# A change to a kernel

A Trainium2 kernel in raw Bass. Each change is traced through the code before it is run; then its result is given, and at the end why.

## The inputs

From the reference program:

~~~python
kernel_name = 'mk_sandwich_d2_jaxref_r8_2b9d07'
~~~

The reference program's inputs, by name, type and shape:

~~~text
L0_attn_x: float32 [2, 2048, 128]
L0_attn_W_qkv: float32 [384, 128]
L0_attn_b_qkv: float32 [384]
L0_ffn_router_w: float32 [8, 128]
L0_ffn_w_fc: float32 [8, 512, 128]
L0_ffn_w_proj: float32 [8, 128, 512]
L0_ffn_shared_fc: float32 [512, 128]
L0_ffn_shared_proj: float32 [128, 512]
L1_attn_W_q: float32 [128, 128]
L1_attn_b_q: float32 [128]
L1_attn_W_k: float32 [128, 128]
L1_attn_b_k: float32 [128]
L1_attn_W_v: float32 [128, 128]
L1_attn_b_v: float32 [128]
L1_attn_W_a: float32 [128, 128]
L1_attn_b_a: float32 [128]
L1_ffn_wqkv: float32 [2, 128, 1536]
L1_ffn_q_scale: float32 [2, 64]
L1_ffn_k_scale: float32 [2, 64]
L1_ffn_wo: float32 [2, 512, 128]
L1_ffn_ln_g: float32 [2, 128]
L1_ffn_ln_b: float32 [2, 128]
L1_ffn_w1: float32 [2, 128, 682]
L1_ffn_b1: float32 [2, 682]
L1_ffn_w2: float32 [2, 341, 128]
L1_ffn_b2: float32 [2, 128]
~~~

## The kernel

This version passes the check below. Parts that the changes do not touch are left out, as marked.

~~~python
from contextlib import ExitStack
import numpy as np
import concourse.bass as bass
from concourse import mybir
ALU = mybir.AluOpType
ACT = mybir.ActivationFunctionType
F32 = mybir.dt.float32
BF16 = mybir.dt.bfloat16
AX = mybir.AxisListType.X
P = 128
B, N = 2, 2048
G = 512
# ... lines 13 to 17 left out
H, DH, W = 8, 64, 64
INNER = H * DH
NM = INNER // P
DEPTH = 2
# ... lines 22 to 27 left out
def constants():
    i = np.arange(P)
# ... lines 30 to 35 stand in the diff
    c["kdecay"] = (ALPHA ** (P - 1.0 - i)).astype(np.float32)[:, None]
    c["causal"] = (d >= 0).astype(np.float32)
    c["pair_ones"] = np.kron(np.eye(2), np.ones((DH, DH))).astype(np.float32)
    c["rank"] = np.broadcast_to(E - np.arange(E, dtype=np.float32), (P, NC, E)).copy()
# ... lines 40 to 42 left out
    before = np.where(k >= q, 0.0, NEG)
# ... lines 44 to 46 left out
    c["band"] = np.stack([np.tile(first, (1, 4)), np.tile(rest, (1, 4))], 1).astype(np.float32)
    half = np.arange(0, DH, 2, dtype=np.float32)
    inv = (1.0 / np.float32(10000.0) ** (half / np.float32(DH))).astype(np.float32)
    t = np.arange(N, dtype=np.float32)
    fr = (t[:, None] * inv[None, :]).astype(np.float32)
# ... lines 52 to 58 left out
    c["rot"] = np.stack([lay(cos * sc, False), lay(sin * sc, True), lay(cos / sc, False), lay(sin / sc, True)], 1).astype(np.float32)
    return c
def sandwich_kernel(nc, a, out):
    with ExitStack() as ctx:
        def sb(name, shape, dt=F32):
            return ctx.enter_context(nc.sbuf_tensor(name, shape, dt))
# ... lines 65 to 71 left out
        bank = [[ctx.enter_context(nc.psum_tensor(f"bank{b}{i}", [P, G], F32)) for i in range(4)] for b in range(B)]
        x = sb("x", [P, B, N])
# ... lines 74 to 79 stand in the diff
        eps = sb("eps", [P, 1])
        cen = {w: sb(f"{w}_cen", [P, B, G]) for w in ("pre", "post")}
        sq = {w: sb(f"{w}_sq", [P, B, G]) for w in ("pre", "post")}
        xn = {w: sb(f"{w}_xn", [P, B, G]) for w in ("pre", "post")}
        br = sb("br", [P, B, G])
# ... lines 85 to 88 left out
        mem = sb("mem", [P, M_END + NC * G + NIT * G // 2])
        arena = mem[:, 0:M_STORE]
# ... lines 91 to 120 stand in the diff
        wfc = arena[:, 0:NE * FF]
        wpj = arena[:, NE * FF:2 * NE * FF].rearrange("p (e f d) -> p e f d", e=NE, f=NF)
        router = sb("router", [P, E])
        rank = sb("rank", [P, NC, E])
# ... lines 125 to 131 left out
        vec = sb("vec", [P, DEPTH, 13])
        pair_ones = sb("pair_ones", [P, P])
        eps6 = sb("eps6", [P, 1])
        ten_ln2 = sb("ten_ln2", [P, 1])
        zero = sb("zero", [P, 1])
        causal = sb("causal", [P, P])
        w_g = sb("w_g", [P, 4 * P])
# ... lines 139 to 145 stand in the diff
            def _(sp):
                for b in range(B):
                    sp.dma_start(x[:, b, :], a["xT"][:, b * N:(b + 1) * N]).then_inc(s_x, 16)
                for t, name in loads0:
# ... lines 150 to 156 left out
                sp.wait_ge(s_loaded, 16 * (len(loads0) + 6))
# ... lines 158 to 162 left out
                sp.dma_start(vec[:, :, :], a["vec"]).then_inc(s_layers, 16)
                sp.dma_start(pair_ones[:, :], a["pair_ones"]).then_inc(s_layers, 16)
            @block.vector
            def _(dve):
# ... lines 167 to 170 left out
                dve.wait_ge(s_loaded, 16 * (len(loads0) + 6))
                nc.vector.tensor_copy(ident_bf[:, :], ident[:, :]).then_inc(s_set, 1)
                nc.vector.tensor_scalar(nb_gate[:, :], b_g[:, 2:3], -1.0, None, ALU.mult).then_inc(s_set, 1)
        S = sems("lin", ln_names("pre") + " qk kv qkT qg kvb kw scores dstate probs state o " + ln_names("post") + " done")
# ... lines 175 to 181 left out
        def tok(it):
            return bass.ds(it * G, G)
        if STAGES >= 1:
            with nc.Block() as block:
                @block.tensor
                def _(pe):
# ... lines 188 to 196 stand in the diff
                            nc.tensor.matmul(bank[b][3][:, :], w_a[:, P:2 * P], xn["pre"][:, b, :], start=True, stop=True
                                             ).then_inc(S["qk"][b], 1)
                            for c in range(NC):
                                mm = nc.tensor.matmul(bank[b][c // 2][:, (c % 2) * 2 * P:(c % 2 + 1) * 2 * P],
                                                      xn["pre"][:, b, c * P:(c + 1) * P], w_a[:, P:3 * P], start=True, stop=True)
# ... lines 202 to 214 left out
                        for b in range(B):
# ... lines 216 to 218 left out
                            for c in range(NC):
                                cs = slice(c * P, (c + 1) * P)
                                nc.tensor.matmul(bank[b][0][:, cs], kv[:, b, c, P:2 * P], pr[:, b, c, :], start=True, stop=False)
# ... lines 222 to 228 stand in the diff
                def _(dve):
                    for b in range(B):
                        nc.vector.memset(st[:, b, NC, :], 0.0).then_inc(S["done"][b], 1)
                        dve.wait_ge(S["done"][b], 1)
# ... lines 233 to 241 stand in the diff
                                nc.vector.tensor_tensor(kv[:, b, 2 * j:2 * j + 2, :],
# ... lines 243 to 245 left out
                        for b in range(B):
                            dve.wait_ge(S["scores"][b], n)
                            nc.vector.tensor_tensor(pr[:, b, :, :], bank[b][2][:, :].rearrange("p (c w) -> p c w", c=NC),
                                                    over_chunks(decay), ALU.mult).then_inc(S["probs"][b], 1)
                            dve.wait_ge(S["dstate"][b], n)
                            nc.vector.tensor_copy(st[:, b, 0, :], st[:, b, NC, :]).then_inc(S["state"][b], 1)
                            for c in range(NC):
                                dve.wait_ge(S["state"][b], it * 5 + 1 + c)
                                nc.vector.scalar_tensor_tensor(st[:, b, c + 1, :], st[:, b, c, :], float(ALPHA ** P),
# ... lines 255 to 273 stand in the diff
                            nc.scalar.activation(kT[:, b, :], bank[b][3][:, :], ACT.Identity, bias=b_qk[:, 1:2]).then_inc(S["qkT"][b], 1)
                        for b in range(B):
                            act.wait_ge(S["kvb"][b], 2 * n)
                            nc.scalar.activation(kw[:, b, :, :], kv[:, b, :, 0:P], ACT.Copy, scale=kdecay[:, 0:1]).then_inc(S["kw"][b], 1)
                        for b in range(B):
# ... lines 279 to 285 stand in the diff
                def _(pool):
                    for b in range(B):
                        nc.gpsimd.sem_inc(S["pre_in"][b], NIT)
                    with pool.Fori(0, NIT) as it:
                        n = it + 1
                        for b in range(B):
                            pool.wait_ge(S["qkT"][b], 2 * n)
                            nc.gpsimd.tensor_tensor(qg[:, b, :].rearrange("p (c w) -> p c w", c=NC),
                                                    qT[:, b, :].rearrange("p (c w) -> p c w", c=NC), over_chunks(qdecay),
                                                    ALU.mult).then_inc(S["qg"][b], 1)
                        for b in range(B):
                            pool.wait_ge(S["post_out"][b], n)
                            nc.gpsimd.tensor_tensor(x[:, b, tok(it)], x[:, b, tok(it)], xn["post"][:, b, :], ALU.add).then_inc(S["done"][b], 1)
        release(S)
        S = sems("moe", ln_names("pre") + " logits sub expd comb route fc relu hid proj acc accT " + ln_names("post") + " done")
# ... lines 301 to 307 left out
        if STAGES >= 2:
            with nc.Block() as block:
                @block.tensor
                def _(pe):
                    pe.wait_ge(s_moe, 32)
# ... lines 313 to 319 stand in the diff
                            pe.wait_ge(S["pre_out"][b], n)
                            for c in range(NC):
                                mm = nc.tensor.matmul(bank[b][3][:, c * E:(c + 1) * E], xn["pre"][:, b, c * P:(c + 1) * P],
                                                      router[:, :], start=True, stop=True)
                            mm.then_inc(S["logits"][b], 1)
                        for k, e in enumerate(ORDER):
                            for b in range(B):
                                for j in range(NF):
                                    if k or j >= 2:
                                        pe.wait_ge(S["relu"][b], it * NE * NF + k * NF + j - 1)
                                    nc.tensor.matmul(bank[b][j % 2][:, :], wfc[:, e * FF + j * P:e * FF + (j + 1) * P],
                                                     xn["pre"][:, b, :], start=True, stop=True).then_inc(S["fc"][b], 1)
# ... lines 332 to 340 left out
                        for b in range(B):
                            pe.wait_ge(S["acc"][b], it * NE + NE)
                            for c in range(NC):
# ... lines 344 to 350 stand in the diff
                def _(dve):
                    def route(b, it):
# ... lines 353 to 359 left out
                        def pick(prob, m, eq, t, k, hot):
                            step(nc.vector.tensor_reduce(rs[:, b, m, :], rt[:, b, prob], AX, ALU.max))
                            step(nc.vector.tensor_tensor(rt[:, b, eq], rt[:, b, prob], spread(m), ALU.is_equal))
                            step(nc.vector.tensor_tensor(rt[:, b, t], rt[:, b, eq], rank[:, :, :], ALU.mult))
# ... lines 364 to 368 left out
                        nc.vector.tensor_tensor(rt[:, b, 0], logits, spread(0), ALU.subtract).then_inc(S["sub"][b], 1)
# ... lines 370 to 372 left out
                        step(nc.vector.tensor_tensor(rt[:, b, 2], rt[:, b, 1], spread(2), ALU.mult))
                        pick(2, 3, 3, 3, 4, 4)
                        step(nc.vector.scalar_tensor_tensor(rt[:, b, 5], rt[:, b, 4], -2.0, rt[:, b, 2], ALU.mult, ALU.add))
# ... lines 376 to 380 left out
                        step(nc.vector.tensor_tensor(rt[:, b, 5], rt[:, b, 3], rt[:, b, 2], ALU.mult))
                        step(nc.vector.tensor_tensor(rt[:, b, 6], rt[:, b, 5], spread(7), ALU.mult))
                        assert done[0] == ROUTE, done[0]
# ... lines 384 to 392 stand in the diff
                                    dve.wait_ge(S["relu"][b], it * NE * NF + k * NF + j + 1)
                                    if k and j == 0:
                                        dve.wait_ge(S["proj"][b], it * NE + k)
                                    nc.vector.tensor_tensor(hid[:, b, j, :], relu[:, b, j, :], relu[:, b, j, :], ALU.mult
                                                            ).then_inc(S["hid"][b], 1)
                            for b in range(B):
# ... lines 399 to 407 left out
                                else:
                                    for c in range(NC):
                                        ins = nc.vector.scalar_tensor_tensor(acc[:, b, c, :], y[:, c * P:(c + 1) * P],
                                                                             rt[:, b, 6, c, e:e + 1], acc[:, b, c, :],
# ... lines 412 to 428 stand in the diff
                            for b in range(B):
# ... lines 430 to 438 left out
                        for b in range(B):
# ... lines 440 to 446 stand in the diff
                def _(pool):
# ... lines 448 to 450 left out
                    with pool.Fori(0, NIT) as it:
                        for b in range(B):
                            pool.wait_ge(S["post_out"][b], it + 1)
                            nc.gpsimd.tensor_tensor(x[:, b, tok(it)], x[:, b, tok(it)], xn["post"][:, b, :], ALU.add).then_inc(S["done"][b], 1)
        release(S)
        S = sems("gate", ln_names("pre") + " proj qk expd plus A la v done")
# ... lines 457 to 460 left out
        if STAGES >= 3:
            with nc.Block() as block:
                @block.tensor
                def _(pe):
# ... lines 465 to 471 stand in the diff
                            pe.wait_ge(S["pre_out"][b], n)
                            for j, to in enumerate((2, 3, 0)):
                                nc.tensor.matmul(bank[b][to][:, :], w_g[:, j * P:(j + 1) * P], xn["pre"][:, b, :],
                                                 start=True, stop=True)
                            for c in range(NC):
                                mm = nc.tensor.matmul(bank[b][1][:, c * P:(c + 1) * P], xn["pre"][:, b, c * P:(c + 1) * P],
# ... lines 478 to 482 left out
                def _(dve):
# ... lines 484 to 492 stand in the diff
                                                    bank[b][1][:, :].rearrange("p (c w) -> p c w", c=NC),
                                                    over_chunks(b_v), ALU.add).then_inc(S["v"][b], 1)
                        for b in range(B):
                            dve.wait_ge(S["expd"][b], n)
                            nc.vector.tensor_scalar(br[:, b, :], br[:, b, :], 1.0, None, ALU.add).then_inc(S["plus"][b], 1)
                            dve.wait_ge(S["plus"][b], n)
                            nc.vector.reciprocal(xn["post"][:, b, :], br[:, b, :]).then_inc(S["A"][b], 1)
                @block.scalar
                def _(act):
                    nc.scalar.preload_act_table_set(LN_EXP)
# ... lines 503 to 509 stand in the diff
                            act.wait_ge(S["proj"][b], n)
                            nc.scalar.activation(br[:, b, :], bank[b][0][:, :], ACT.Exp, bias=nb_gate[:, 0:1], scale=-1.0).then_inc(S["expd"][b], 1)
                            nc.scalar.activation(qs_[:, b, tok(it)], bank[b][2][:, :], ACT.Relu, bias=b_g[:, 0:1]).then_inc(S["qk"][b], 1)
                            nc.scalar.activation(ks_[:, b, tok(it)], bank[b][3][:, :], ACT.Relu, bias=b_g[:, 1:2]).then_inc(S["qk"][b], 1)
                        for b in range(B):
                            act.wait_ge(S["A"][b], n)
                            nc.scalar.activation(la[:, b, tok(it)], xn["post"][:, b, :], ACT.Ln, bias=eps6[:, :]).then_inc(S["la"][b], 1)
# ... lines 517 to 521 left out
        S = sems("gla", "sum eL wk vone wkt wktok scores dstate probs state nd plus rec init " + ln_names("post") + " done")
# ... lines 523 to 528 left out
        if STAGES >= 3:
            with nc.Block() as block:
                @block.tensor
                def _(pe):
                    pe.wait_ge(S["init"][1], 1)
                    with pe.Fori(0, NIT) as it:
# ... lines 535 to 551 left out
                        for b in range(B):
                            pe.wait_ge(S["probs"][b], n)
                            pe.wait_ge(S["state"][b], 5 * n)
                            for half, values in ((0, None), (1, ones)):
                                for c in range(NC):
                                    cs = slice(c * P, (c + 1) * P)
                                    v = vone[:, b, c, 0:P] if values is None else values
                                    nc.tensor.matmul(bank[b][half][:, cs], v, pr3[:, b, c, :], start=True, stop=False)
                                    mm = nc.tensor.matmul(bank[b][half][:, cs], st3[:, b, c, half * P:(half + 1) * P],
# ... lines 561 to 567 stand in the diff
                def _(dve):
                    for b in range(B):
# ... lines 570 to 572 left out
                    with dve.Fori(0, NIT) as it:
                        n = it + 1
                        for b in range(B):
                            dve.wait_ge(S["eL"][b], n)
                            nc.vector.tensor_tensor(wkb[:, b, :], ks_[:, b, tok(it)], cen["pre"][:, b, :], ALU.mult).then_inc(S["wk"][b], 1)
                        for b in range(B):
                            dve.wait_ge(S["scores"][b], n)
                            nc.vector.tensor_tensor(pr3[:, b, :, :], bank[b][1][:, :].rearrange("p (c w) -> p c w", c=NC),
                                                    over_chunks(causal), ALU.mult).then_inc(S["probs"][b], 1)
# ... lines 582 to 589 left out
                        for b in range(B):
                            dve.wait_ge(S["nd"][b], n)
                            nc.vector.tensor_scalar(xn["pre"][:, b, :], bank[b][1][:, :], 1e-6, None, ALU.add).then_inc(S["plus"][b], 1)
                            dve.wait_ge(S["plus"][b], n)
                            nc.vector.reciprocal(sq["pre"][:, b, :], xn["pre"][:, b, :]).then_inc(S["rec"][b], 1)
# ... lines 595 to 604 stand in the diff
                    for b in range(B):
                        act.wait_ge(S["sum"][b], 1)
                    with act.Fori(0, NIT) as it:
                        n = it + 1
                        for b in range(B):
                            nc.scalar.activation(cen["pre"][:, b, :], la[:, b, tok(it)], ACT.Exp).then_inc(S["eL"][b], 1)
                        for b in range(B):
                            act.wait_ge(S["wkt"][b], n)
# ... lines 613 to 619 stand in the diff
                def _(pool):
                    for b in range(B):
# ... lines 622 to 626 left out
                    with pool.Fori(0, NIT) as it:
                        for b in range(B):
                            nc.gpsimd.tensor_copy(vone[:, b, :, 0:P], vs[:, b, tok(it)].rearrange("p (c w) -> p c w", c=NC)
                                                  ).then_inc(S["vone"][b], 1)
                        for b in range(B):
                            pool.wait_ge(S["post_out"][b], it + 1)
                            nc.gpsimd.tensor_tensor(x[:, b, tok(it)], x[:, b, tok(it)], xn["post"][:, b, :], ALU.add).then_inc(S["done"][b], 1)
        release(S)
        LO, HI = slice(0, DH), slice(DH, P)
# ... lines 636 to 644 left out
        y1 = carve(B * (G + 1)).rearrange("p (b g) -> p b g", b=B)
# ... lines 646 to 648 left out
        prob = [cen["pre"], sq["pre"]]
        probT = [cen["post"], sq["post"]]
        oT = xn["post"]
        hs = xn["post"]
        small = sb("small", [P, B, 4, H])
        NU = 2 * B * NC
        S = sems("start", ln_names("pre"))
        if STAGES >= 4:
            with nc.Block() as block:
# ... lines 658 to 661 left out
                def _(pe):
# ... lines 663 to 671 stand in the diff
                    nc.vector.tensor_copy(band[:, 0, :], rot[:, 0, :]).then_inc(s_set, 1)
# ... lines 673 to 678 left out
                    dve.wait_ge(s_set, 6 + NIT + 3 * B)
# ... lines 680 to 691 stand in the diff
                def _(act):
                    nc.scalar.preload_act_table_set(LN_EXP)
# ... lines 694 to 700 stand in the diff
                def _(pool):
# ... lines 702 to 704 left out
        for l in range(DEPTH if STAGES >= 4 else 0):
# ... lines 706 to 716 left out
            S = sems(f"layer{l}", "nokeys go hcp xy sqr nrm r rotd t3 qk halo v vcp sc0 sc1 mx0 mx1 ex0 ex1 rec0 rec1 pn0 pn1 pt0 pt1 ptc0 ptc1 pv oc wo y1 ln hn ag gl u w2 y2 "
# ... lines 718 to 722 left out
            with nc.Block() as block:
                @block.sync
                def _(sp):
                    sp.dma_start(rot[:, :, :], a["rot"][:, :, 0:G]).then_inc(s_rot, 16)
                    with sp.Fori(0, NIT) as it:
                        n = it + 1
                        for b in range(B):
                            sp.wait_ge(S["vcp"][b], NC * it + 1)
                            sp.dma_start(vb[HI, b, 0, :], vb[HI, b, NC, :]).then_inc(s_vb[b], 16)
                            sp.wait_ge(s_vb[b], 48 * it + 16)
                            sp.wait_ge(S["vcp"][b], NC * n)
                            sp.dma_start(vb[LO, b, 0:NC, :], vt[LO, b, :, :]).then_inc(s_vb[b], 16)
                            sp.dma_start(vb[HI, b, 1:NC + 1, :], vt[HI, b, :, :]).then_inc(s_vb[b], 16)
                        for b in range(B):
                            sp.wait_ge(S["rotd"][b], 16 * n)
                        sp.dma_start(rot[:, :, :], a["rot"][:, :, bass.ds((n % NIT) * G, G)]).then_inc(s_rot, 16)
                    sp.wait_ge(s_rot, 16 * (NIT + 1))
                @block.tensor
                def _(pe):
# ... lines 742 to 778 left out
                    with pe.Fori(0, NIT) as it:
# ... lines 780 to 791 left out
                                nc.tensor.matmul(bank[b][2][:, :], pair_ones[:, :], sq["pre"][:, b, :], start=True, stop=True
                                                 ).then_inc(S["nrm"][b], 1)
# ... lines 794 to 819 left out
                        values(it, *unit(NU - 1))
# ... lines 821 to 828 stand in the diff
                            for b in range(B):
# ... lines 830 to 832 left out
                                nc.tensor.matmul(bank[b][0][0:HC[j], :], w_1[:, j * P:j * P + HC[j]], br[:, b, :], start=True, stop=True)
                                nc.tensor.matmul(bank[b][1][0:HC[j], :], w_1[:, HID + j * P:HID + j * P + HC[j]], br[:, b, :],
                                                 start=True, stop=True).then_inc(S["ag"][b], 1)
                            for b in range(B):
                                pe.wait_ge(S["u"][b], it * 3 + j + 1)
                                mm = nc.tensor.matmul(bank[b][2][:, :], w_2[0:HC[j], j, :], xn["pre"][0:HC[j], b, :],
# ... lines 839 to 841 left out
                def _(dve):
                    for b in range(B):
                        nc.vector.memset(y1[:, b, G:G + 1], 0.0).then_inc(S["y2"][b], 1)
                        dve.wait_ge(S["y2"][b], 1)
                        nc.vector.memset(kr[:, b, :, G:W + G], 0.0).then_inc(S["nokeys"][b], 1)
                    with dve.Fori(0, NIT) as it:
                        n = it + 1
                        dve.wait_ge(s_rot, 16 * n)
                        for m in range(8):
                            s0, t0 = (0, 0) if m < NM else (2, 2)
                            for b in range(B):
# ... lines 853 to 855 left out
                                nc.vector.scalar_tensor_tensor(xn["pre"][:, b, :], bank[b][1][:, :], vec[:, l, s0 + 1:s0 + 2],
                                                               rot[:, t0 + 1, :], ALU.mult, ALU.mult).then_inc(S["rotd"][b], 1)
                                dve.wait_ge(S["sqr"][b], it * 8 + m + 1)
                                nc.vector.scalar_tensor_tensor(cen["pre"][:, b, :], bank[b][0][:, :], vec[:, l, s0:s0 + 1],
                                                               rot[:, t0, :], ALU.mult, ALU.mult).then_inc(S["rotd"][b], 1)
# ... lines 861 to 866 left out
                                nc.vector.scalar_tensor_tensor(to, cen["post"][:, b, :], 1e12, cen["pre"][:, b, :], ALU.min, ALU.mult
                                                               ).then_inc(S["qk"][b], 1)
                        for t in range(NU + 1):
# ... lines 870 to 878 left out
                            if t < NU:
# ... lines 880 to 885 left out
                                nc.vector.tensor_scalar(small[:, b, 0, hs4], small[:, b, 3, hs4], -8.0, None, ALU.mult
                                                        ).then_inc(S[f"mx{p}"][b], 1)
                        for b in range(B):
                            dve.wait_ge(S["wo"][b], NC * n)
                            nc.vector.tensor_copy(y1[HI, b, 0:1], y1[HI, b, G:G + 1]).then_inc(S["y1"][b], 1)
                            dve.wait_ge(S["y1"][b], 3 * it + 1)
                            nc.vector.tensor_tensor(y1[LO, b, 0:G], yin[LO, b, bass.ds(it * G, G)], bank[b][3][LO, :], ALU.add
                                                    ).then_inc(S["y1"][b], 1)
                            nc.vector.tensor_tensor(y1[HI, b, 1:G + 1], yin[HI, b, bass.ds(it * G + 1, G)], bank[b][3][HI, :], ALU.add
# ... lines 895 to 904 stand in the diff
                        for j in range(3):
                            for b in range(B):
# ... lines 907 to 910 left out
                                nc.vector.scalar_tensor_tensor(xn["pre"][rows, b, :], bank[b][0][rows, :], vec[rows, l, 6 + j:7 + j],
                                                               cen["post"][rows, b, :], ALU.add, ALU.mult).then_inc(S["u"][b], 1)
                        for b in range(B):
                            dve.wait_ge(S["w2"][b], 3 * n)
                            nc.vector.scalar_tensor_tensor(yout[LO, b, bass.ds(it * G, G)], bank[b][2][LO, :], vec[LO, l, 12:13],
                                                           y1[LO, b, 0:G], ALU.add, ALU.add).then_inc(S["y2"][b], 1)
                            nc.vector.scalar_tensor_tensor(yout[HI, b, bass.ds(it * G + 1, G)], bank[b][2][HI, :], vec[HI, l, 12:13],
                                                           y1[HI, b, 1:G + 1], ALU.add, ALU.add).then_inc(S["y2"][b], 1)
                            dve.wait_ge(S["y2"][b], 2 * n + 1)
                @block.scalar
                def _(act):
                    nc.scalar.preload_act_table_set(LN_EXP)
                    with act.Fori(0, NIT) as it:
                        n = it + 1
                        for b in range(B):
                            act.wait_ge(S["y2"][b], 2 * it + 1)
                            nc.scalar.activation(hs[:, b, :], yin[:, b, bass.ds(it * G, G)], ACT.Copy).then_inc(S["hcp"][b], 1)
                        for m in range(8):
                            for b in range(B):
                                act.wait_ge(S["xy"][b], it * 8 + m + 1)
                                nc.scalar.activation(sq["pre"][:, b, :], bank[b][0][:, :], ACT.Square).then_inc(S["sqr"][b], 1)
                            for b in range(B):
# ... lines 933 to 935 left out
                                nc.scalar.activation(cen["post"][:, b, :], bank[b][2][:, :], ACT.Ln, scale=2.0 ** 20).then_inc(S["r"][b], 1)
# ... lines 937 to 944 left out
                        for t in range(NU + 4):
# ... lines 946 to 953 left out
                            if t < NU:
                                b, p, c = unit(t)
                                act.wait_ge(S[f"mx{p}"][b], (it * NC + c + 1) * 2)
                                for m in range(NM):
                                    k = p * NM + m
                                    ex = nc.scalar.activation(prob[p][:, b, m * P:(m + 1) * P], bank[b][p][:, m * P:(m + 1) * P],
                                                              ACT.Exp, bias=small[:, b, 0, k:k + 1], scale=8.0,
# ... lines 961 to 967 stand in the diff
                        for j in range(3):
                            for b in range(B):
# ... lines 970 to 973 left out
                                nc.scalar.activation(cen["post"][rows, b, :], bank[b][1][rows, :], ACT.Gelu, bias=vec[rows, l, 9 + j:10 + j]
# ... lines 975 to 977 left out
                def _(pool):
                    for b in range(B):
                        pool.wait_ge(S["nokeys"][b], 1)
                    with pool.Fori(0, NIT) as it:
# ... lines 982 to 986 left out
                        for m in range(8):
                            for b in range(B):
                                pool.wait_ge(S["rotd"][b], (it * 8 + m + 1) * 2)
                                nc.gpsimd.tensor_tensor(cen["pre"][:, b, :], cen["pre"][:, b, :], xn["pre"][:, b, :], ALU.add
                                                        ).then_inc(S["t3"][b], 1)
            release(S)
        S = sems("end", ln_names("post") + " half done")
        if STAGES >= 4:
            yf = y[DEPTH % 2]
            with nc.Block() as block:
                @block.tensor
                def _(pe):
# ... lines 999 to 1005 stand in the diff
                def _(dve):
# ... lines 1007 to 1016 stand in the diff
                    with act.Fori(0, NIT) as it:
                        n = it + 1
                        for b in range(B):
                            act.wait_ge(S["done"][b], n)
# ... lines 1021 to 1027 stand in the diff
                def _(pool):
                    for b in range(B):
                        nc.gpsimd.sem_inc(S["done"][b], 1)
                    with pool.Fori(0, NIT) as it:
                        for b in range(B):
                            pool.wait_ge(S["post_out"][b], it + 1)
                            nc.gpsimd.tensor_tensor(x[:, b, tok(it)], x[:, b, tok(it)], xn["post"][:, b, :], ALU.add).then_inc(S["done"][b], 1)
# ... lines 1035 to 1043 left out
def kernel(**inputs):
# ... lines 1045 to 1065 left out
    vec = np.zeros((P, DEPTH, 13), np.float32)
# ... lines 1067 to 1091 left out
~~~

## The check

Each version is built for the chip and then run in the instruction-level simulator with its race detector on. The run must end, and the outputs must be finite and agree with the reference within bounds. A version can fail by a data race, a semaphore race, a deadlock, NaN or inf, wrong values, a read of memory that it has not written, or a refusal by the build. The simulator fills memory that was never written with NaN and refuses most reads of bytes that still belong to an earlier tile. The race detector takes semaphore waits and drains, with what follows from them, as order. Queue order serves between TensorE's matmuls and transposes, except in the row-tile case below; on another engine it does not order a compute instruction's write after an earlier compute instruction's read, whatever the distance. It also counts as data races, when nothing orders them, two engines on one PSUM bank and 32-partition quadrant, reads included; two matmuls from different row tiles of one tiling mode into one bank and quadrant; and two Pool instructions in which different Q7 cores both read or both write the same 16 partitions, the cores being counted from each operand's start partition. A wait on an engine's compute instruction covers its earlier compute instructions. Most reads of SBUF or PSUM bytes last written under another tensor's name are refused, padding included.

## Change 1, to the kernel above

~~~diff
--- before.py
+++ after.py
@@ -30,6 +30,7 @@
     c = {}
     c["ident"] = np.eye(P, dtype=np.float32)
     c["mean_w"] = np.full((P, P), 1.0 / P, np.float32)
+    c["center_w"] = (np.eye(P) - 1.0 / P).astype(np.float32)
     d = i[None, :] - i[:, None]
     c["decay"] = (np.where(d >= 0, ALPHA ** np.maximum(d, 0), 0.0) / np.sqrt(P)).astype(np.float32)
     c["qdecay"] = np.broadcast_to(ALPHA ** (i + 1.0) / np.sqrt(P), (P, P)).astype(np.float32)
@@ -74,6 +75,7 @@
         ident = sb("ident", [P, P])
         ident_bf = sb("ident_bf", [P, P], BF16)
         mean_w = sb("mean_w", [P, P])
+        center_w = sb("center_w", [P, P])
         decay = sb("decay", [P, P])
         qdecay = sb("qdecay", [P, P])
         kdecay = sb("kdecay", [P, 1])
@@ -91,30 +93,27 @@
         store = mem[:, M_STORE:M_LAYERS]
         def over_chunks(t):
             return t[:, None, :].to_broadcast([P, NC, t.shape[-1]])
-        LN = "in mean cen sq var rstd out"
+        LN = "in cen sq var rstd out"
         def ln_names(pre):
             return " ".join(f"{pre}_{s}" for s in LN.split())
-        def ln_pe_mean(pe, S, pre, b, n, src, psum):
+        def ln_pe_center(pe, S, pre, b, n, src, psum):
             pe.wait_ge(S[f"{pre}_in"][b], n)
-            nc.tensor.matmul(psum[:, :], mean_w[:, :], src, start=True, stop=True).then_inc(S[f"{pre}_mean"][b], 1)
+            nc.tensor.matmul(psum[:, :], center_w[:, :], src, start=True, stop=True).then_inc(S[f"{pre}_cen"][b], 1)
+        def ln_act_square(act, S, pre, b, n, psum, scratch=None):
+            act.wait_ge(S[f"{pre}_cen"][b], n)
+            nc.scalar.activation(sq[scratch or pre][:, b, :], psum[:, :], ACT.Square).then_inc(S[f"{pre}_sq"][b], 1)
         def ln_pe_var(pe, S, pre, b, n, psum, scratch=None):
             pe.wait_ge(S[f"{pre}_sq"][b], n)
             nc.tensor.matmul(psum[:, :], mean_w[:, :], sq[scratch or pre][:, b, :], start=True, stop=True).then_inc(S[f"{pre}_var"][b], 1)
-        def ln_dve_center(dve, S, pre, b, n, src, psum, scratch=None):
-            dve.wait_ge(S[f"{pre}_mean"][b], n)
-            nc.vector.tensor_tensor(cen[scratch or pre][:, b, :], src, psum[:, :], ALU.subtract).then_inc(S[f"{pre}_cen"][b], 1)
-        def ln_act_square(act, S, pre, b, n, scratch=None):
-            act.wait_ge(S[f"{pre}_cen"][b], n)
-            nc.scalar.activation(sq[scratch or pre][:, b, :], cen[scratch or pre][:, b, :], ACT.Square).then_inc(S[f"{pre}_sq"][b], 1)
         def ln_act_rstd(act, S, pre, b, n, psum, scratch=None):
             to = sq[scratch or pre]
             act.wait_ge(S[f"{pre}_var"][b], n)
             nc.scalar.activation(to[:, b, :], psum[:, :], ACT.Ln, bias=eps[:, :]).then_inc(S[f"{pre}_rstd"][b], 1)
             act.wait_ge(S[f"{pre}_rstd"][b], 2 * n - 1)
             nc.scalar.activation(to[:, b, :], to[:, b, :], ACT.Exp, scale=-0.5).then_inc(S[f"{pre}_rstd"][b], 1)
-        def ln_dve_scale(dve, S, pre, b, n, dst):
+        def ln_dve_scale(dve, S, pre, b, n, dst, psum):
             dve.wait_ge(S[f"{pre}_rstd"][b], 2 * n)
-            nc.vector.tensor_tensor(dst, cen[pre][:, b, :], sq[pre][:, b, :], ALU.mult).then_inc(S[f"{pre}_out"][b], 1)
+            nc.vector.tensor_tensor(dst, psum[:, :], sq[pre][:, b, :], ALU.mult).then_inc(S[f"{pre}_out"][b], 1)
         w_a = store[:, 0:3 * P]
         b_qk = sb("b_qk", [P, 2])
         b_kv = sb("b_kv", [P, 2 * P])
@@ -139,7 +138,7 @@
         b_g = sb("b_g", [P, 3])
         nb_gate = sb("nb_gate", [P, 1])
         b_v = sb("b_v", [P, P])
-        loads0 = [(ident, "ident"), (mean_w, "mean_w"), (decay, "decay"), (qdecay, "qdecay"), (kdecay, "kdecay"), (causal, "causal"),
+        loads0 = [(ident, "ident"), (mean_w, "mean_w"), (center_w, "center_w"), (decay, "decay"), (qdecay, "qdecay"), (kdecay, "kdecay"), (causal, "causal"),
                   (w_g, "w_gT"), (b_g, "b_gT")]
         with nc.Block() as block:
             @block.sync
@@ -188,9 +187,9 @@
                     with pe.Fori(0, NIT) as it:
                         n = it + 1
                         for b in range(B):
-                            ln_pe_mean(pe, S, "pre", b, n, x[:, b, tok(it)], bank[b][0])
-                        for b in range(B):
-                            ln_pe_var(pe, S, "pre", b, n, bank[b][1])
+                            ln_pe_center(pe, S, "pre", b, n, x[:, b, tok(it)], bank[b][0])
+                        for b in range(B):
+                            ln_pe_var(pe, S, "pre", b, n, bank[b][2])
                         for b in range(B):
                             pe.wait_ge(S["pre_out"][b], n)
                             nc.tensor.matmul(bank[b][2][:, :], w_a[:, 0:P], xn["pre"][:, b, :], start=True, stop=True)
@@ -222,7 +221,7 @@
                                 mm = nc.tensor.matmul(bank[b][0][:, cs], st[:, b, c, :], qg[:, b, cs], start=False, stop=True)
                             mm.then_inc(S["o"][b], 1)
                         for b in range(B):
-                            ln_pe_mean(pe, S, "post", b, n, br[:, b, :], bank[b][1])
+                            ln_pe_center(pe, S, "post", b, n, br[:, b, :], bank[b][1])
                         for b in range(B):
                             ln_pe_var(pe, S, "post", b, n, bank[b][2])
                 @block.vector
@@ -233,9 +232,7 @@
                     with dve.Fori(0, NIT) as it:
                         n = it + 1
                         for b in range(B):
-                            ln_dve_center(dve, S, "pre", b, n, x[:, b, tok(it)], bank[b][0])
-                        for b in range(B):
-                            ln_dve_scale(dve, S, "pre", b, n, xn["pre"][:, b, :])
+                            ln_dve_scale(dve, S, "pre", b, n, xn["pre"][:, b, :], bank[b][0])
                         for b in range(B):
                             dve.wait_ge(S["kv"][b], n)
                             for j in range(2):
@@ -255,19 +252,17 @@
                                                                bank[b][3][:, c * P:(c + 1) * P], ALU.mult, ALU.add
                                                                ).then_inc(S["state"][b], 1)
                         for b in range(B):
-                            ln_dve_center(dve, S, "post", b, n, br[:, b, :], bank[b][1])
-                        for b in range(B):
                             dve.wait_ge(S["done"][b], n)
-                            ln_dve_scale(dve, S, "post", b, n, xn["post"][:, b, :])
+                            ln_dve_scale(dve, S, "post", b, n, xn["post"][:, b, :], bank[b][1])
                 @block.scalar
                 def _(act):
                     nc.scalar.preload_act_table_set(LN_EXP)
                     with act.Fori(0, NIT) as it:
                         n = it + 1
                         for b in range(B):
-                            ln_act_square(act, S, "pre", b, n)
-                        for b in range(B):
-                            ln_act_rstd(act, S, "pre", b, n, bank[b][1])
+                            ln_act_square(act, S, "pre", b, n, bank[b][0])
+                        for b in range(B):
+                            ln_act_rstd(act, S, "pre", b, n, bank[b][2])
                         for b in range(B):
                             act.wait_ge(S["qk"][b], n)
                             nc.scalar.activation(qT[:, b, :], bank[b][2][:, :], ACT.Identity, bias=b_qk[:, 0:1]).then_inc(S["qkT"][b], 1)
@@ -279,7 +274,7 @@
                             act.wait_ge(S["o"][b], n)
                             nc.scalar.activation(br[:, b, :], bank[b][0][:, :], ACT.Copy).then_inc(S["post_in"][b], 1)
                         for b in range(B):
-                            ln_act_square(act, S, "post", b, n)
+                            ln_act_square(act, S, "post", b, n, bank[b][1])
                         for b in range(B):
                             ln_act_rstd(act, S, "post", b, n, bank[b][2])
                 @block.gpsimd
@@ -313,7 +308,7 @@
                     with pe.Fori(0, NIT) as it:
                         n = it + 1
                         for b in range(B):
-                            ln_pe_mean(pe, S, "pre", b, n, x[:, b, tok(it)], bank[b][0])
+                            ln_pe_center(pe, S, "pre", b, n, x[:, b, tok(it)], bank[b][0])
                         for b in range(B):
                             ln_pe_var(pe, S, "pre", b, n, bank[b][1])
                         for b in range(B):
@@ -344,7 +339,7 @@
                                 mm = nc.tensor.transpose(bank[b][3][:, c * P:(c + 1) * P], acc[:, b, c, :], ident[:, :])
                             mm.then_inc(S["accT"][b], 1)
                         for b in range(B):
-                            ln_pe_mean(pe, S, "post", b, n, br[:, b, :], bank[b][2])
+                            ln_pe_center(pe, S, "post", b, n, br[:, b, :], bank[b][2])
                         for b in range(B):
                             ln_pe_var(pe, S, "post", b, n, bank[b][3])
                 @block.vector
@@ -384,9 +379,7 @@
                     with dve.Fori(0, NIT) as it:
                         n = it + 1
                         for b in range(B):
-                            ln_dve_center(dve, S, "pre", b, n, x[:, b, tok(it)], bank[b][0])
-                        for b in range(B):
-                            ln_dve_scale(dve, S, "pre", b, n, xn["pre"][:, b, :])
+                            ln_dve_scale(dve, S, "pre", b, n, xn["pre"][:, b, :], bank[b][0])
                         for k, e in enumerate(ORDER):
                             for b in range(B):
                                 for j in range(NF):
@@ -412,17 +405,15 @@
                                                                              ALU.mult, ALU.add)
                                     ins.then_inc(S["acc"][b], 1)
                         for b in range(B):
-                            ln_dve_center(dve, S, "post", b, n, br[:, b, :], bank[b][2])
-                        for b in range(B):
                             dve.wait_ge(S["done"][b], n)
-                            ln_dve_scale(dve, S, "post", b, n, xn["post"][:, b, :])
+                            ln_dve_scale(dve, S, "post", b, n, xn["post"][:, b, :], bank[b][2])
                 @block.scalar
                 def _(act):
                     nc.scalar.preload_act_table_set(LN_EXP)
                     with act.Fori(0, NIT) as it:
                         n = it + 1
                         for b in range(B):
-                            ln_act_square(act, S, "pre", b, n)
+                            ln_act_square(act, S, "pre", b, n, bank[b][0])
                         for b in range(B):
                             ln_act_rstd(act, S, "pre", b, n, bank[b][1])
                         for k, e in enumerate(ORDER):
@@ -440,7 +431,7 @@
                             act.wait_ge(S["accT"][b], n)
                             nc.scalar.activation(br[:, b, :], bank[b][3][:, :], ACT.Copy).then_inc(S["post_in"][b], 1)
                         for b in range(B):
-                            ln_act_square(act, S, "post", b, n)
+                            ln_act_square(act, S, "post", b, n, bank[b][2])
                         for b in range(B):
                             ln_act_rstd(act, S, "post", b, n, bank[b][3])
                 @block.gpsimd
@@ -465,7 +456,7 @@
                     with pe.Fori(0, NIT) as it:
                         n = it + 1
                         for b in range(B):
-                            ln_pe_mean(pe, S, "pre", b, n, x[:, b, tok(it)], bank[b][0])
+                            ln_pe_center(pe, S, "pre", b, n, x[:, b, tok(it)], bank[b][0])
                         for b in range(B):
                             ln_pe_var(pe, S, "pre", b, n, bank[b][1])
                         for b in range(B):
@@ -484,9 +475,7 @@
                     with dve.Fori(0, NIT) as it:
                         n = it + 1
                         for b in range(B):
-                            ln_dve_center(dve, S, "pre", b, n, x[:, b, tok(it)], bank[b][0])
-                        for b in range(B):
-                            ln_dve_scale(dve, S, "pre", b, n, xn["pre"][:, b, :])
+                            ln_dve_scale(dve, S, "pre", b, n, xn["pre"][:, b, :], bank[b][0])
                         for b in range(B):
                             dve.wait_ge(S["proj"][b], n)
                             nc.vector.tensor_tensor(vs[:, b, tok(it)].rearrange("p (c w) -> p c w", c=NC),
@@ -503,7 +492,7 @@
                     with act.Fori(0, NIT) as it:
                         n = it + 1
                         for b in range(B):
-                            ln_act_square(act, S, "pre", b, n)
+                            ln_act_square(act, S, "pre", b, n, bank[b][0])
                         for b in range(B):
                             ln_act_rstd(act, S, "pre", b, n, bank[b][1])
                         for b in range(B):
@@ -561,7 +550,7 @@
                                                           qs_[:, b, bass.ds(it * G + c * P, P)], start=False, stop=True)
                             mm.then_inc(S["nd"][b], 1)
                         for b in range(B):
-                            ln_pe_mean(pe, S, "post", b, n, br[:, b, :], bank[b][2])
+                            ln_pe_center(pe, S, "post", b, n, br[:, b, :], bank[b][2])
                         for b in range(B):
                             ln_pe_var(pe, S, "post", b, n, bank[b][3])
                 @block.vector
@@ -595,10 +584,8 @@
                             dve.wait_ge(S["rec"][b], n)
                             nc.vector.tensor_tensor(br[:, b, :], sq["pre"][:, b, :], bank[b][0][:, :], ALU.mult).then_inc(S["post_in"][b], 1)
                         for b in range(B):
-                            ln_dve_center(dve, S, "post", b, n, br[:, b, :], bank[b][2])
-                        for b in range(B):
                             dve.wait_ge(S["done"][b], n)
-                            ln_dve_scale(dve, S, "post", b, n, xn["post"][:, b, :])
+                            ln_dve_scale(dve, S, "post", b, n, xn["post"][:, b, :], bank[b][2])
                 @block.scalar
                 def _(act):
                     nc.scalar.preload_act_table_set(LN_EXP)
@@ -613,7 +600,7 @@
                             nc.scalar.activation(wkt[:, b, :, :], bank[b][0][:, :].rearrange("p (c w) -> p c w", c=NC), ACT.Copy
                                                  ).then_inc(S["wktok"][b], 1)
                         for b in range(B):
-                            ln_act_square(act, S, "post", b, n)
+                            ln_act_square(act, S, "post", b, n, bank[b][2])
                         for b in range(B):
                             ln_act_rstd(act, S, "post", b, n, bank[b][3])
                 @block.gpsimd
@@ -663,9 +650,11 @@
                     with pe.Fori(0, NIT) as it:
                         n = it + 1
                         for b in range(B):
-                            ln_pe_mean(pe, S, "pre", b, n, x[:, b, tok(it)], bank[b][0])
+                            ln_pe_center(pe, S, "pre", b, n, x[:, b, tok(it)], bank[b][0])
                         for b in range(B):
                             ln_pe_var(pe, S, "pre", b, n, bank[b][1])
+                        for b in range(B):
+                            pe.wait_ge(S["pre_out"][b], 2 * n)
                 @block.vector
                 def _(dve):
                     dve.wait_ge(s_band, 16)
@@ -680,12 +669,10 @@
                     with dve.Fori(0, NIT) as it:
                         n = it + 1
                         for b in range(B):
-                            ln_dve_center(dve, S, "pre", b, n, x[:, b, tok(it)], bank[b][0])
-                        for b in range(B):
                             dve.wait_ge(S["pre_rstd"][b], 2 * n)
-                            nc.vector.tensor_tensor(y[0][LO, b, bass.ds(it * G, G)], cen["pre"][LO, b, :], sq["pre"][LO, b, :], ALU.mult
+                            nc.vector.tensor_tensor(y[0][LO, b, bass.ds(it * G, G)], bank[b][0][LO, :], sq["pre"][LO, b, :], ALU.mult
                                                     ).then_inc(S["pre_out"][b], 1)
-                            nc.vector.tensor_tensor(y[0][HI, b, bass.ds(it * G + 1, G)], cen["pre"][HI, b, :], sq["pre"][HI, b, :], ALU.mult
+                            nc.vector.tensor_tensor(y[0][HI, b, bass.ds(it * G + 1, G)], bank[b][0][HI, :], sq["pre"][HI, b, :], ALU.mult
                                                     ).then_inc(S["pre_out"][b], 1)
                             dve.wait_ge(S["pre_out"][b], 2 * n)
                 @block.scalar
@@ -694,7 +681,7 @@
                     with act.Fori(0, NIT) as it:
                         n = it + 1
                         for b in range(B):
-                            ln_act_square(act, S, "pre", b, n)
+                            ln_act_square(act, S, "pre", b, n, bank[b][0])
                         for b in range(B):
                             ln_act_rstd(act, S, "pre", b, n, bank[b][1])
                 @block.gpsimd
@@ -821,8 +808,8 @@
                         project(it, unit(NU - 1)[0], unit(NU - 1)[2])
                         for b in range(B):
                             pe.wait_ge(S["y1"][b], 3 * n)
-                            nc.tensor.matmul(bank[b][0][:, :], mean_w[:, :], y1[:, b, 0:G], start=True, stop=True
-                                             ).then_inc(S["mid_mean"][b], 1)
+                            nc.tensor.matmul(bank[b][0][:, :], center_w[:, :], y1[:, b, 0:G], start=True, stop=True
+                                             ).then_inc(S["mid_cen"][b], 1)
                         for b in range(B):
                             ln_pe_var(pe, S, "mid", b, n, bank[b][1], "pre")
                         for j in range(3):
@@ -895,10 +882,8 @@
                                                     ).then_inc(S["y1"][b], 1)
                             dve.wait_ge(S["y1"][b], 3 * n)
                         for b in range(B):
-                            ln_dve_center(dve, S, "mid", b, n, y1[:, b, 0:G], bank[b][0], "pre")
-                        for b in range(B):
                             dve.wait_ge(S["mid_rstd"][b], 2 * n)
-                            nc.vector.scalar_tensor_tensor(br[:, b, :], cen["pre"][:, b, :], vec[:, l, 4:5], sq["pre"][:, b, :],
+                            nc.vector.scalar_tensor_tensor(br[:, b, :], bank[b][0][:, :], vec[:, l, 4:5], sq["pre"][:, b, :],
                                                            ALU.mult, ALU.mult).then_inc(S["ln"][b], 1)
                             dve.wait_ge(S["ln"][b], n)
                             nc.vector.tensor_scalar(br[:, b, :], br[:, b, :], vec[:, l, 5:6], None, ALU.add).then_inc(S["hn"][b], 1)
@@ -961,7 +946,7 @@
                                                               accum_out=small[:, b, 1, k:k + 1])
                                 ex.then_inc(S[f"ex{p}"][b], 1)
                         for b in range(B):
-                            ln_act_square(act, S, "mid", b, n, "pre")
+                            ln_act_square(act, S, "mid", b, n, bank[b][0], "pre")
                         for b in range(B):
                             ln_act_rstd(act, S, "mid", b, n, bank[b][1], "pre")
                         nc.scalar.preload_act_table_set("gelu_and_others")
@@ -999,7 +984,7 @@
                     with pe.Fori(0, NIT) as it:
                         n = it + 1
                         for b in range(B):
-                            ln_pe_mean(pe, S, "post", b, n, br[:, b, :], bank[b][0])
+                            ln_pe_center(pe, S, "post", b, n, br[:, b, :], bank[b][0])
                         for b in range(B):
                             ln_pe_var(pe, S, "post", b, n, bank[b][1])
                 @block.vector
@@ -1007,10 +992,8 @@
                     with dve.Fori(0, NIT) as it:
                         n = it + 1
                         for b in range(B):
-                            ln_dve_center(dve, S, "post", b, n, br[:, b, :], bank[b][0])
-                        for b in range(B):
                             dve.wait_ge(S["done"][b], n)
-                            ln_dve_scale(dve, S, "post", b, n, xn["post"][:, b, :])
+                            ln_dve_scale(dve, S, "post", b, n, xn["post"][:, b, :], bank[b][0])
                             dve.wait_ge(S["post_out"][b], n)
                 @block.scalar
                 def _(act):
@@ -1021,7 +1004,7 @@
                             nc.scalar.activation(br[LO, b, :], yf[LO, b, bass.ds(it * G, G)], ACT.Copy).then_inc(S["half"][b], 1)
                             nc.scalar.activation(br[HI, b, :], yf[HI, b, bass.ds(it * G + 1, G)], ACT.Copy).then_inc(S["post_in"][b], 1)
                         for b in range(B):
-                            ln_act_square(act, S, "post", b, n)
+                            ln_act_square(act, S, "post", b, n, bank[b][0])
                         for b in range(B):
                             ln_act_rstd(act, S, "post", b, n, bank[b][1])
                 @block.gpsimd
~~~

### Trace

1. Hunks in order.
 - Constants and `sb`: new `center_w` = I − 1/128, [128,128] fp32, 512 bytes per partition.
 - Helpers: the `mean` semaphore goes. PE writes the centred value to PSUM and increments `cen`; ACT squares from PSUM; DVE scales from PSUM. `ln_dve_center` is gone.
 - `loads0`: one more entry.
 - lin: pre centre in bank 0, pre variance moved from bank 1 to bank 2; post centre bank 1, variance bank 2.
 - moe: pre banks 0/1, post 2/3. gate: 0/1. gla: post 2/3.
 - start: 0/1, with a new PE wait `pre_out >= 2n`. layers mid: 0/1, scratch "pre". end: 0/1.

2. Names, arguments and loading. Every printed call of `ln_act_square` gains a bank: lin twice, moe twice, gate, gla, start, mid, end. `ln_dve_scale` gains one in lin, moe, gate, gla and end; start and mid are inline. The mid call passes `bank[b][0], "pre"`, matching `(psum, scratch)`. `mid_mean` becomes `mid_cen`, which `ln_names` makes. `center_w` arrives through `loads0`, and both printed waits use `16 * (len(loads0) + 6)`, so the count follows. The line turning the constants into DRAM inputs is left out. The SBUF total cannot be formed; the growth is 512 bytes.

3. Operand legality and arithmetic. `center_w` is symmetric, so `lhsT.T @ rhs` gives x minus its column mean over 128 partitions. Moving width is 512 fp32, one bank. The Trainium skill's PSUM page allows a VectorE instruction at most one PSUM tensor input; each new one has `psum` plus an SBUF `sq`, and in mid the third operand is the pointer scalar `vec`. Start's halves begin all operands at 0 or 64. Variance is still `mean_w` times the squares.

4. lin, n=1: centre to bank 0, `cen`=1, ACT squares, `sq`=1, PE variance to bank 2, ACT Ln then Exp, `rstd`=2, DVE reads bank 0, `pre_out`=1. May PE touch bank 0 or 2 before that? Its next writes follow `pe.wait_ge(S["pre_out"][b], n)`, in the same b. No.

5. lin, n=2. Bank 0 was last read by ACT's copy to `br`, whose `post_in`=1 PE waited for. Bank 2 was last read by ACT's post Ln of n=1; pre variance waits `pre_sq`=2, a later ACT instruction, and a wait covers earlier ones. DVE's `probs` read of bank 2 was waited for before the `o` matmuls, provided the left-out lines 216-218 hold the wait those matmuls need. Bank 1 is read late by DVE's post scale; its next write is the token matmuls with c=2,3, after `pre_out`=2, later on DVE than that scale. The move to bank 2 thus removes the exposure.

6. lin SBUF. Can Square of n=2 overwrite `sq["pre"]` while DVE scale n=1 reads it, now that `cen` no longer comes from DVE? `cen`=2 comes from PE after it waited `pre_out`=1. `sq["post"]`: post `cen`=2 follows PE's `pre_out`=2, which follows DVE's post scale of n=1. The last trip, n=NIT, has the same chain and then the block end.

7. moe. Fc writes banks 0 and 1 only after the loop that waits `pre_out` for both b. Post centre sits in bank 2 until DVE's post scale. The next iteration's pre work uses banks 0 and 1; logits in bank 3 follow `pre_out`=n+1, so whatever next uses bank 2 comes after that on PE, and that value is later than DVE's scale. Variance in bank 3: `br` copies have been waited through `post_in`. `sq` reuse closes as in step 6.

8. gate is the delicate one. DVE reads bank 1 for `vs` in trip n, and PE's variance of n+1 writes bank 1. Formerly `pre_sq` n+1 followed DVE's `cen`; that link has gone. Is there another? ACT, at the end of trip n, executes `act.wait_ge(S["A"][b], n)` for both b; DVE increments `A` after its `v` instructions. Square n+1 comes later on ACT, so `pre_sq`=n+1 carries that wait to PE. With n=1: `v` reads, `A`=1, ACT waits, Square, `sq`=2, variance. Ordered for every trip.

9. gate bank 0: its last reader is still ACT's Exp, after DVE's scale; what holds the next centre sits in left-out lines 478-482 and served the same last reader. DVE's new read is covered by `pre_out`, which PE waits for before `w_g` writes bank 0.

10. gla. DVE's late read of bank 2 versus PE's next trip: scores and key transposes read `wkb`, so need `wk`=n+1, later on DVE than both scales; the waits themselves are in left-out 535-551. ACT's eL write of `cen["pre"]` follows ACT's earlier `wkt` wait, itself behind `wk`. `sq["post"]` n+1 is behind `nd` and `post_in` n+1 on DVE.

11. start. Without a downstream matmul, could centre n+1 overwrite bank 0 under DVE? The new `pe.wait_ge(S["pre_out"][b], 2 * n)` stops it: two increments per trip, 2, 4, … 2·NIT. It also protects `sq["pre"]`. No cycle: DVE needs only `rstd` of the same trip.

12. mid. `sq["pre"]` is `prob[1]`; Square waits `mid_cen` from PE, behind all earlier PE transposes and DVE's `y1`=3n. Bank 0 holds the centred value until DVE's `ln`; the first `w_1` matmul reads `br`, complete only at `hn`, after `ln` (the wait is in left-out 830-832). Next trip's Square is behind `y2` and later PE work.

13. end. Centre n=2 waits `post_in`=2. ACT gives it after `done>=2`: one initial increment plus Pool's first addition, which waited `post_out`=1 from DVE. So bank 0 and `sq["post"]` are free. `half` is untouched.

14. Dropped writes of `cen`: printed later readers (gla exponentials, rotary products, the layer blocks' Ln/Exp and Gelu outputs, probabilities) each write it first in their own block. No printed line reads a stale value.

15. Weighing: the riskiest new access is gate's variance write to bank 1 against DVE's `vs` read, closed by ACT's wait on `A` before the next Square. No fault remains on printed lines; residual risk lies in left-out waits and the SBUF total. The forecast is a pass.

Verdict before the run: it passes the check (chance of passing: 87 in 100).

### Result

The version passed the check.

## Why change 1 passed

A near version failed with a data race:

~~~text
PsumBankConflict: PSUM bank conflict (core 0): DVE READ(bank00) and the earlier PE WRITE(bank00) both use PSUM bank 0, partitions 0-31, and nothing orders them: the earlier instruction is PE instruction #2061 and engine DVE is only synchronized with PE instructions through #2059.
Prior Instruction I-2475 :  PE Matmult out=[dt.float32@bank00_set:[[512, 128], [1, 512]]] in=[dt.float32@x_set:R[PE_tmp_2473][[4096, 128], [1, 512]], dt.float32@center_w_set:[[128, 128], [1, 128]]] start_tensor_calc=True stop_tensor_calc=True tile_size=(128, 128) tile_position=(0, 0)  update:S[start_pre_cen_0]++1
[cut]
~~~

From that version to this one:

~~~diff
--- before.py
+++ after.py
@@ -654,4 +654,6 @@
                         for b in range(B):
                             ln_pe_var(pe, S, "pre", b, n, bank[b][1])
+                        for b in range(B):
+                            pe.wait_ge(S["pre_out"][b], 2 * n)
                 @block.vector
                 def _(dve):
~~~

The weakest place is the start block. DVE now reads the centred value straight from PSUM, `bank[b][0][LO, :]` and `bank[b][0][HI, :]`. No later matmul in that PE loop waits for those reads before the next trip's `ln_pe_center` overwrites bank 0. The old code had DVE read the mean from bank 0 early and write the difference to SBUF, and PE's variance waited, through ACT's square, behind that subtraction.

The only differing lines are `for b in range(B): pe.wait_ge(S["pre_out"][b], 2 * n)` in that loop. Without them the near version failed. Its message names a PE write to `bank00` that takes `x_set` and `center_w_set` and updates `start_pre_cen_0`, so it is the start block's centring matmul for b=0.

DVE is synchronized with PE only through #2059, and the write is #2061. Four matmuls per trip run centre, centre, variance, variance. So #2059 is likely variance b=0 of one trip and #2061 the next trip's centre. The message names only a DVE read of `bank00`; it is likely the `y[0]` product.

With the wait, `pre_out` reaches 2n only after both halves are read, and PE then goes on. The rule is one engine at a time on a PSUM bank and quadrant unless ordered; it stands in the message and in the Trainium skill's PSUM page.

On a chip. No chip run of this version is shown, and a pass in the simulator leaves that open.

The trace in hindsight. The forecast was right. Step 11 decided it: it asked whether "centre n+1" could "overwrite bank 0 under DVE" and closed it with the `pre_out` wait at 2n, which the near run confirms. Step 15 named the gate block's bank 1 as the riskiest access; its chain through `A` stands in printed code, but no printed run isolates it. Steps 5, 9, 10 and 12 rested partly on left-out waits, and step 2 on the left-out input handling and an unformed SBUF total. The pass settles these for the build and simulator only.

To carry over. When a value that was copied out of PSUM is instead left there for a late reader, check in each loop that the next trip's matmul into that bank waits for that reader, above all in a loop with no downstream matmul that already waits.
